# Per-image semaphore clearing shared among four engines, with the handle list and some long lines laid out again

A Trainium2 kernel in raw Bass, reviewed for correctness before it was run.

## The reference

~~~python
import numpy as np
import jax
import jax.numpy as jnp
def _softmax(x, axis=-1):
    return jax.nn.softmax(x, axis=axis)
def _gelu(x):
    return jax.nn.gelu(x, approximate=True)
def _silu(x):
    return jax.nn.silu(x)
def _sigmoid(x):
    return jax.nn.sigmoid(x)
def _layernorm(x, axis=-1, eps=1e-5):
    m = jnp.mean(x, axis=axis, keepdims=True)
    v = jnp.var(x, axis=axis, keepdims=True)
    return (x - m) / jnp.sqrt(v + eps)
def _scatter_add(tgt, idx, src, axis=0):
    return tgt.at[idx].add(src)
def _segment_sum(src, seg, n):
    return jax.ops.segment_sum(src, seg, n)
kernel_name = 'mk_vit_tower_cls_d1_tok_img256_2c6c84'
def setup_inputs(seed: int = 0):
    np.random.seed(seed)
    _w = jnp.asarray
    def _rec_inputs():
        import jax
        import jax.numpy as jnp
        _rk = jax.random.key(seed)
        x = (-0.000392918 + 0.999932 * jax.random.normal(jax.random.fold_in(_rk, 1), (2, 64, 64, 256), jnp.float32))
        cls_tok = 0.02 * jax.random.normal(jax.random.fold_in(_rk, 5), (1, 1, 256), jnp.float32)
        return x, cls_tok
    x, cls_tok = _rec_inputs()
    def _L0_tok_setup():
        import jax, jax.numpy as jnp
        import numpy as np
        from jax import lax
        BN_EPS = 1e-05
        key = jax.random.key(seed)
        ks = jax.random.split(key, 9)
        B, H, W, C = (16, 64, 64, 256)
        return {'x': jax.random.normal(ks[0], (B, H, W, C), dtype=jnp.float32), 'bn_gamma': jax.random.uniform(ks[1], (C,), dtype=jnp.float32, minval=0.5, maxval=1.5), 'bn_beta': jax.random.normal(ks[2], (C,), dtype=jnp.float32) * 0.1, 'bn_mean': jax.random.normal(ks[3], (C,), dtype=jnp.float32) * 0.1, 'bn_var': jax.random.uniform(ks[4], (C,), dtype=jnp.float32, minval=0.5, maxval=1.5), 'conv_w': jax.random.normal(ks[5], (C, 1, 3, 3), dtype=jnp.float32) * (1.0 / 3.0), 'conv_b': jax.random.normal(ks[6], (C,), dtype=jnp.float32) * 0.1, 'lin_w': jax.random.normal(ks[7], (C, C), dtype=jnp.float32) * (1.0 / np.sqrt(C)), 'lin_b': jax.random.normal(ks[8], (C,), dtype=jnp.float32) * 0.1}
    _L0_tok_all = _L0_tok_setup()
    _L0_tok_in = {k: v for k, v in _L0_tok_all.items() if k in ('bn_gamma', 'bn_beta', 'bn_mean', 'bn_var', 'conv_w', 'conv_b', 'lin_w', 'lin_b', )}
    del _L0_tok_all
    def _L0_attn_setup():
        import jax, jax.numpy as jnp
        import numpy as np
        key = jax.random.key(seed)
        ks = jax.random.split(key, 4)
        B, S, D = (4, 4096, 256)
        x = jax.random.normal(ks[0], (B, S, D), dtype=jnp.float32)
        Wq = jax.random.normal(ks[1], (D, D), dtype=jnp.float32) * 0.02
        Wk = jax.random.normal(ks[2], (D, D), dtype=jnp.float32) * 0.02
        Wv = jax.random.normal(ks[3], (D, D), dtype=jnp.float32) * 0.02
        bq = jnp.zeros((D,), dtype=jnp.float32)
        bk = jnp.zeros((D,), dtype=jnp.float32)
        bv = jnp.zeros((D,), dtype=jnp.float32)
        return {'x': x, 'Wq': Wq, 'bq': bq, 'Wk': Wk, 'bk': bk, 'Wv': Wv, 'bv': bv}
    _L0_attn_all = _L0_attn_setup()
    _L0_attn_in = {k: v for k, v in _L0_attn_all.items() if k in ('Wq', 'bq', 'Wk', 'bk', 'Wv', 'bv', )}
    del _L0_attn_all
    def _L0_ffn_setup():
        import math
        import jax, jax.numpy as jnp
        import numpy as np
        CAPACITY_FACTOR = 1.25
        key = jax.random.key(seed)
        ks = jax.random.split(key, 5)
        B, L, D, F, E = (8, 8192, 256, 1024, 8)
        h = jax.random.normal(ks[0], (B, L, D), dtype=jnp.float32)
        gate_w = jax.random.normal(ks[1], (D, E), dtype=jnp.float32) * 0.02
        gate_b = jnp.zeros((E,), dtype=jnp.float32)
        w1 = jax.random.normal(ks[2], (E, D, F), dtype=jnp.float32) * (1.0 / math.sqrt(D))
        b1 = jnp.zeros((E, F), dtype=jnp.float32)
        w2 = jax.random.normal(ks[3], (E, F, D), dtype=jnp.float32) * (1.0 / math.sqrt(F))
        b2 = jnp.zeros((E, D), dtype=jnp.float32)
        return {'h': h, 'gate_w': gate_w, 'gate_b': gate_b, 'w1': w1, 'b1': b1, 'w2': w2, 'b2': b2}
    _L0_ffn_all = _L0_ffn_setup()
    _L0_ffn_in = {k: v for k, v in _L0_ffn_all.items() if k in ('gate_w', 'gate_b', 'w1', 'b1', 'w2', 'b2', )}
    del _L0_ffn_all
    return {
        "x": x,
        "cls_tok": cls_tok,
        "L0_tok_bn_gamma": _L0_tok_in["bn_gamma"],
        "L0_tok_bn_beta": _L0_tok_in["bn_beta"],
        "L0_tok_bn_mean": _L0_tok_in["bn_mean"],
        "L0_tok_bn_var": _L0_tok_in["bn_var"],
        "L0_tok_conv_w": _L0_tok_in["conv_w"],
        "L0_tok_conv_b": _L0_tok_in["conv_b"],
        "L0_tok_lin_w": _L0_tok_in["lin_w"],
        "L0_tok_lin_b": _L0_tok_in["lin_b"],
        "L0_attn_Wq": _L0_attn_in["Wq"],
        "L0_attn_bq": _L0_attn_in["bq"],
        "L0_attn_Wk": _L0_attn_in["Wk"],
        "L0_attn_bk": _L0_attn_in["bk"],
        "L0_attn_Wv": _L0_attn_in["Wv"],
        "L0_attn_bv": _L0_attn_in["bv"],
        "L0_ffn_gate_w": _L0_ffn_in["gate_w"],
        "L0_ffn_gate_b": _L0_ffn_in["gate_b"],
        "L0_ffn_w1": _L0_ffn_in["w1"],
        "L0_ffn_b1": _L0_ffn_in["b1"],
        "L0_ffn_w2": _L0_ffn_in["w2"],
        "L0_ffn_b2": _L0_ffn_in["b2"],
    }
def reference(x, cls_tok, L0_tok_bn_gamma, L0_tok_bn_beta, L0_tok_bn_mean, L0_tok_bn_var, L0_tok_conv_w, L0_tok_conv_b, L0_tok_lin_w, L0_tok_lin_b, L0_attn_Wq, L0_attn_bq, L0_attn_Wk, L0_attn_bk, L0_attn_Wv, L0_attn_bv, L0_ffn_gate_w, L0_ffn_gate_b, L0_ffn_w1, L0_ffn_b1, L0_ffn_w2, L0_ffn_b2):
    import jax
    import jax.numpy as jnp
    def _L0_tok_ref(x, bn_gamma, bn_beta, bn_mean, bn_var, conv_w, conv_b, lin_w, lin_b):
        import jax, jax.numpy as jnp
        import numpy as np
        from jax import lax
        BN_EPS = 1e-05
        x = jnp.transpose(x, (0, 3, 1, 2))
        B, C, H, W = x.shape
        scale = bn_gamma / jnp.sqrt(bn_var + BN_EPS)
        shift = bn_beta - bn_mean * scale
        xn = x * scale[None, :, None, None] + shift[None, :, None, None]
        y = lax.conv_general_dilated(xn, conv_w, window_strides=(1, 1), padding='SAME', feature_group_count=C, dimension_numbers=('NCHW', 'OIHW', 'NCHW')) + conv_b[None, :, None, None]
        y = jnp.transpose(y.reshape(B, C, H * W), (0, 2, 1))
        return jnp.einsum('bnc,dc->bnd', y, lin_w) + lin_b
    def _L0_attn_ref(x, Wq, bq, Wk, bk, Wv, bv):
        import jax, jax.numpy as jnp
        import numpy as np
        Q = jnp.einsum('bsd,de->bse', x, Wq) + bq
        K = jnp.einsum('bsd,de,->bse'.replace(',->', '->'), x, Wk) + bk
        V = jnp.einsum('bsd,de->bse', x, Wv) + bv
        scale = 1.0 / jnp.sqrt(jnp.asarray(Q.shape[-1], dtype=jnp.float32))
        scores = jnp.einsum('bqd,bkd->bqk', Q, K) * scale
        weights = jax.nn.softmax(scores, axis=-1)
        return jnp.einsum('bqk,bkd->bqd', weights, V)
    def _L0_ffn_ref(h, gate_w, gate_b, w1, b1, w2, b2):
        import math
        import jax, jax.numpy as jnp
        import numpy as np
        CAPACITY_FACTOR = 1.25
        B, L, D = h.shape
        E = gate_w.shape[1]
        T = B * L
        C = max(1, math.ceil(CAPACITY_FACTOR * T / E))
        x = h.reshape(T, D)
        logits = x @ gate_w + gate_b
        probs = jax.nn.softmax(logits, axis=-1)
        idx = jnp.argmax(probs, axis=-1)
        prb = jnp.take_along_axis(probs, idx[:, None], axis=1)[:, 0]
        one_hot = jax.nn.one_hot(idx, E, dtype=jnp.float32)
        pos = (jnp.cumsum(one_hot, axis=0) * one_hot).sum(-1).astype(jnp.int32) - 1
        kept = pos < C
        pos_safe = jnp.where(kept, pos, C)
        buf = jnp.zeros((E, C, D), dtype=h.dtype).at[idx, pos_safe].set(x, mode='drop')
        hmid = jax.nn.relu(jnp.einsum('ecd,edf->ecf', buf, w1) + b1[:, None, :])
        ybuf = jnp.einsum('ecf,efd->ecd', hmid, w2) + b2[:, None, :]
        pos_g = jnp.minimum(pos, C - 1)
        y_tok = ybuf[idx, pos_g] * (prb * kept)[:, None]
        y = y_tok.reshape(B, L, D)
        y = jnp.nan_to_num(y, nan=0.0, posinf=10000.0, neginf=-10000.0)
        return y
    h = _L0_tok_ref(x, L0_tok_bn_gamma, L0_tok_bn_beta, L0_tok_bn_mean, L0_tok_bn_var, L0_tok_conv_w, L0_tok_conv_b, L0_tok_lin_w, L0_tok_lin_b)
    h = jnp.concatenate([jnp.broadcast_to(cls_tok, (h.shape[0], 1, h.shape[2])), h], axis=1)
    h = h + _L0_attn_ref(_layernorm(h, axis=-1), L0_attn_Wq, L0_attn_bq, L0_attn_Wk, L0_attn_bk, L0_attn_Wv, L0_attn_bv)
    h = h + _L0_ffn_ref(_layernorm(h, axis=-1), L0_ffn_gate_w, L0_ffn_gate_b, L0_ffn_w1, L0_ffn_b1, L0_ffn_w2, L0_ffn_b2)
    return h
_drawn_inputs = setup_inputs
def setup_inputs(seed=0):
    import zlib
    import numpy as np
    out = dict(_drawn_inputs(seed))
    spreads = {'L0_attn_bq': (0.0, 0.8),
     'L0_attn_bk': (0.0, 2.0),
     'L0_attn_bv': (0.0, 0.1),
     'L0_ffn_gate_b': (0.0, 0.1),
     'L0_ffn_b1': (0.0, 0.635),
     'L0_ffn_b2': (0.0, 0.448)}
    factors = {'cls_tok': 172.677, 'L0_attn_Wq': 6.379, 'L0_attn_Wk': 7.384}
    for name, (base, spread) in spreads.items():
        noise = np.random.default_rng([zlib.crc32(name.encode()), seed]).standard_normal(out[name].shape)
        drawn = base * np.exp(spread * noise) if base else spread * noise
        out[name] = jnp.asarray(drawn.astype(out[name].dtype))
    for name, factor in factors.items():
        out[name] = (out[name] * factor).astype(out[name].dtype)
    return out
~~~

## The kernel before

This version passed the check below.

Parts that the change does not touch are left out, as marked.

~~~python
import concourse.bass as bass
from concourse import mybir
F32, F16, I32 = mybir.dt.float32, mybir.dt.float16, mybir.dt.int32
ALU, ACT, AX = mybir.AluOpType, mybir.ActivationFunctionType, mybir.AxisListType
B, IMG, D, E, F = 2, 64, 256, 8, 1024
P = 128
NP = IMG * IMG
N = NP + 1
T = B * N
DC, FC = D // P, F // P
CAP = -(-5 * T // (4 * E))
GT = -(-CAP // P)
STRIDE = GT * P
QB = 512
NQB = NP // QB
SUB = QB // P
KT = NP // P + 1
LAST = KT - 1
NT = LAST
KEYED = 256
ROWS8 = QB // IMG
UPPER = 3
PW = IMG + 2
VW = D + 1
ROW = 2 * D + 1
A_SCALE, P_SCALE, TOP = 2.0 ** 10, 2.0 ** 14, 2.0 ** 13
NONE = T
BIG = float(2 ** 20)
EPS = 1e-5
class Names:
    pass
def semaphores(nc, names):
    return [nc.alloc_semaphore(n) for n in names.split()]
def clear(nc, s):
    with nc.Block() as block:
        @block.gpsimd
        def _(pool):
            for handle in s.handles:
                pool.sem_clear(handle)
def setup(nc, g, a):
    s = Names()
    s.w_in, s.qkv_in, s.vec_in, s.c_made, s.w0_max, s.w0_red, s.sc_made, s.w0_hi = semaphores(
        nc, "w_in qkv_in vec_in c_made w0_max w0_red sc_made w0_hi")
    W = (a["L0_attn_Wq"], a["L0_attn_Wk"], a["L0_attn_Wv"])
    with nc.Block() as block:
        @block.sync
        def _(sp):
            for i in range(3):
                sp.dma_start(g.w_raw[:, i], W[i].rearrange("(c p) e -> p c e", p=P)).then_inc(s.qkv_in, 16)
            sp.dma_start(g.lin_t[:], a["lin_wT"].rearrange("(c p) d -> p c d", p=P)).then_inc(s.w_in, 16)
            sp.dma_start(g.gate_w[:], a["L0_ffn_gate_w"].rearrange("(c p) e -> p c e", p=P)).then_inc(s.w_in, 16)
            sp.dma_start(g.taps[:], a["conv_taps"].rearrange("(c p) k -> p c k", p=P)).then_inc(s.w_in, 16)
            for dst, n in ((g.lin_b, "L0_tok_lin_b"), (g.bv, "L0_attn_bv"), (g.gate_b, "L0_ffn_gate_b")):
                sp.dma_start(dst[:], a[n].rearrange("(a n) -> a n", a=1).to_broadcast((P, a[n].shape[0])))\
                    .then_inc(s.w_in, 16)
            sp.wait_ge(s.c_made, 1)
            sp.dma_start(g.table.rearrange("(p n) a -> p (n a)", p=P), g.none_i[:]).then_inc(s.w_in, 16)
            sp.dma_start(g.rows[T:T + 1, :], g.zrow[0:1, :]).then_inc(s.w_in, 16)
            sp.wait_ge(s.w_in, 16 * 8)
        @block.gpsimd
        def _(pool):
            pool.memset(g.ones[:], 1.0)
            pool.memset(g.none_f[:], float(NONE))
            pool.memset(g.zrow[:], 0.0)
            pool.memset(g.ident[:], 0.0)
            pool.memset(g.expo[:], -0.5)
            pool.memset(g.carry[:], 0.0)
            pool.memset(g.ones16[:], 1.0)
            pool.iota(g.iota_i[:], [[P, SUB]], base=0, channel_multiplier=1)
            pool.iota(g.weight_i[:], [[0, SUB], [-1, E]], base=E, channel_multiplier=0)
            pool.iota(g.base_i[:], [[0, SUB], [STRIDE, E]], base=-1, channel_multiplier=0)
            pool.drain()
            pool.affine_select(out=g.ident[:], in_=g.ident[:], compare_op=ALU.not_equal, fill=1.0, base=0,
                               pattern=[[-1, P]], channel_multiplier=1)
            pool.affine_select(out=g.upper[:], in_=g.ones16[:], compare_op=ALU.is_ge, fill=0.0, base=0,
                               pattern=[[1, P]], channel_multiplier=-1)
            pool.tensor_copy(g.none_i[:], g.none_f[:])
            pool.tensor_copy(g.tok_f[:], g.iota_i[:])
            pool.tensor_copy(g.weight[:], g.weight_i[:])
            pool.tensor_copy(g.slot0[:], g.base_i[:])
            pool.drain().then_inc(s.c_made, 1)
            pool.wait_ge(s.w0_max, 1)
            pool.partition_all_reduce(g.mx[:, 0:6], g.mx[:, 0:6], P, bass.bass_isa.ReduceOp.max).then_inc(s.w0_red, 1)
            pool.wait_ge(s.sc_made, 1)
            pool.tensor_tensor(g.bn_r[:], g.bn_v[:], g.expo[:, 0:DC], ALU.pow)
# ... lines 86 to 149 left out
def tokenizer(nc, g, a, b, s):
# ... lines 151 to 168 left out
    with nc.Block() as block:
        @block.sync
        def _(sp):
            def load(i, k):
                wait(sp, s.xn, i - 1)
                load_strip(g, a, sp, b, i, k, s.x_in[k])
            def store(i):
                wait(sp, s.h_made, i + 1)
                sp.dma_start(g.h_res[b, bass.ds(i * QB, QB), :].rearrange("(t p) d -> p t d", p=P), g.h[:])\
                    .then_inc(s.h_out, 16)
            with sp.Fori(1, NQB // 2) as r:
                load(r * 2, 0)
                load(r * 2 + 1, 1)
            with sp.Fori(0, NQB) as i:
                store(i)
            sp.wait_ge(s.h_out, 16 * NQB)
        @block.scalar
        def _(act):
            nc.scalar.activation(g.warm[:], g.ones[:, 0:1], ACT.Exp)
            act.wait_ge(s.cleared, 1)
            def padded(r, k):
                wait(act, s.x_in[k], r * 16)
                for c in range(DC):
                    nc.scalar.activation(xp[:, c, bass.ds(r * (2 * ROWS8) + (k * ROWS8 + 1), ROWS8), 1:1 + IMG],
                                         g.x_in[:, k, c].rearrange("p (r w) -> p r w", w=IMG), ACT.Identity,
                                         scale=g.bn_s[:, c:c + 1], bias=g.bn_h[:, c:c + 1])
                act.drain().then_inc(s.xn, 1)
            def start(i, k):
                act.wait_ge(s.upper, i + 1)
                wait(act, s.lin, i - 1)
                for c in range(DC):
                    mm = nc.scalar.activation(g.y_t[:, k, c], ps[:, 6 + c], ACT.Identity, bias=g.vecs[:, 4, c:c + 1])
# ... lines 201 to 212 left out
            def high(i, k):
                act.wait_ge(s.aT, i + 1)
                wait(act, s.proj, i * 6 - 5)
                nc.scalar.activation(g.a_hi[:, k], ps[:, 2:4], ACT.Copy, scale=A_SCALE).then_inc(s.a_hi, 1)
            def project(i):
                for m in range(6):
                    act.wait_ge(s.proj, i * 6 + m + 2)
                    act.wait_ge(s.p_lo, i * 6 + m + 1)
                    bias = g.bqk[:, m // 2, m % 2:m % 2 + 1] if m < 4 else 0.0
                    nc.scalar.activation(g.p_f[:, m % 2], ps[:, 4 + m % 2], ACT.Identity,
                                         scale=g.ratio[:, m // 2:m // 2 + 1], bias=bias)
                    act.drain().then_inc(s.p_f, 1)
                    out, src = projected(m, i, (g.q_hi, g.k_hi, g.v_hi))
                    nc.scalar.activation(out, src, ACT.Copy).then_inc(s.p_hi, 1)
            def one(i, k, stages):
                if "a" in stages and not (isinstance(i, int) and i == 0):
# ... lines 229 to 235 left out
        def _(pool):
            def root(i):
                pool.wait_ge(s.var, i + 1)
                pool.tensor_tensor(g.rstd[:], g.var[:], g.expo[:, 0:SUB], ALU.pow).then_inc(s.rstd, 1)
            def low(i):
                for m in range(6):
                    pool.wait_ge(s.p_hi, i * 6 + m + 1)
                    out, src = projected(m, i, (g.q_lo, g.k_lo, g.v_lo))
                    hi, _ = projected(m, i, (g.q_hi, g.k_hi, g.v_hi))
                    pool.tensor_tensor(out, src, hi, ALU.subtract).then_inc(s.p_lo, 1)
            def one(i, k, stages):
                if "c" in stages:
# ... lines 248 to 253 left out
        def _(pe):
            def upper(i):
                pe.wait_ge(s.xn, i + 1)
                wait(pe, s.started, i)
                for c in range(DC):
                    for tap in range(UPPER):
                        last = nc.tensor.matmul(ps[:, 6 + c], g.t_diag[:, c, tap], under(c, i, tap),
                                                start=tap == 0, stop=tap == UPPER - 1)
                last.then_inc(s.upper, 1)
            def linear(i, k):
                pe.wait_ge(s.y_t, i + 1)
                wait(pe, s.h_made, i)
                for t in range(SUB):
                    for c in range(DC):
                        last = nc.tensor.matmul(ps[:, t // 2, (t % 2) * D:(t % 2 + 1) * D],
                                                g.y_t[:, k, c, t * P:(t + 1) * P], g.lin_t[:, c],
                                                start=c == 0, stop=c == DC - 1)
                last.then_inc(s.lin, 1)
            def turn(i):
                pe.wait_ge(s.a, i + 1)
# ... lines 274 to 539 left out
def ep_pool_root(nc, g, s, pool, n, np_, nt):
    pool.wait_ge(s.var2, n + 1)
    pool.tensor_tensor(g.rstd[0:np_, 0:nt], g.var[0:np_, 0:nt], g.expo[0:np_, 0:nt], ALU.pow).then_inc(s.rstd2, 1)
def ep_norm(nc, g, s, dve, n, np_, nt):
    dve.wait_ge(s.rstd2, n + 1)
    for t in range(nt):
        nc.vector.tensor_scalar(g.row[0:np_, t, 0:D], g.row[0:np_, t, D:2 * D], g.mv[0:np_, t, 0:1],
                                g.rstd[0:np_, t:t + 1], ALU.subtract, ALU.mult)
    dve.drain().then_inc(s.z, 1)
def ep_turn(nc, g, s, pe, n, c, np_, nt):
    pe.wait_ge(s.z, n + 1)
    if c:
        pe.wait_ge(s.z_t, n * DC + c)
    for t in range(nt):
        last = nc.tensor.transpose(g.ps[:, 7, t * P:t * P + np_], g.row[0:np_, t, c * P:(c + 1) * P],
                                   g.ident[0:np_, 0:np_])
    last.then_inc(s.zT, 1)
def ep_columns(nc, g, s, act, n, c, np_, nt):
    act.wait_ge(s.zT, n * DC + c + 1)
    src = g.ps[:, 7, 0:nt * P] if np_ == P else g.ps[:, 7, 0:np_]
    nc.scalar.activation(g.z_t[:, c, 0:nt * P] if np_ == P else g.z_t[:, c, 0:np_], src, ACT.Copy).then_inc(s.z_t, 1)
def ep_logits(nc, g, s, pe, n, np_, nt):
    pe.wait_ge(s.z_t, n * DC + DC)
    for t in range(nt):
        for c in range(DC):
            last = nc.tensor.matmul(g.ps[0:np_, 7, t * E:(t + 1) * E], g.z_t[:, c, t * P:t * P + np_], g.gate_w[:, c],
                                    start=c == 0, stop=c == DC - 1)
    last.then_inc(s.logits, 1)
def ep_exp(nc, g, s, act, n, np_, nt):
    act.wait_ge(s.l_sub, n + 1)
    nc.scalar.activation(g.r_e[0:np_, 0:nt], g.r_l[0:np_, 0:nt], ACT.Exp).then_inc(s.l_exp, 1)
def ep_route(nc, g, s, dve, n, np_, nt):
    v = nc.vector
    l, e, key, oh = (x[0:np_, 0:nt] for x in (g.r_l, g.r_e, g.r_k, g.r_oh))
    m, d, k = (x[0:np_, 0:nt] for x in (g.r_m, g.r_d, g.r_x))
    wide = lambda x: x.unsqueeze(2).to_broadcast((np_, nt, E))
    dve.wait_ge(s.logits, n + 1)
    v.tensor_tensor(l, g.ps[0:np_, 7, 0:nt * E].rearrange("p (t e) -> p t e", e=E),
                    g.gate_b[0:np_].unsqueeze(1).to_broadcast((np_, nt, E)), ALU.add)
# ... lines 579 to 581 left out
    v.tensor_tensor(l, l, wide(m), ALU.subtract)
    dve.drain().then_inc(s.l_sub, 1)
    dve.wait_ge(s.l_exp, n + 1)
    v.reduce_max(m, e, axis=AX.X)
    v.reduce_sum(d, e, axis=AX.X)
# ... lines 587 to 595 left out
    v.tensor_tensor(oh, key, wide(k), ALU.is_equal)
    dve.drain().then_inc(s.routed, 1)
def ep_prefix(nc, g, s, pe, n, np_, nt):
    pe.wait_ge(s.routed, n + 1)
    for t in range(nt):
        out = g.ps[0:np_, 7, 64 + t * E:64 + (t + 1) * E]
# ... lines 602 to 604 left out
    for t in range(nt):
        last = nc.tensor.matmul(g.ps[:, 7, 128:128 + E], g.ones16[0:np_, :], g.r_oh[0:np_, t], start=t == 0,
                                stop=t == nt - 1)
    last.then_inc(s.prefix, 1)
def ep_slots(nc, g, s, dve, n, np_, nt):
    v = nc.vector
    c, d = g.r_l[0:np_, 0:nt], g.r_e[0:np_, 0:nt]
    dve.wait_ge(s.prefix, n + 1)
    if isinstance(n, int) and n == 0:
        v.memset(g.idx_f[:], BIG)
# ... lines 615 to 633 left out
    v.tensor_scalar(g.tok_f[:], g.tok_f[:], float(QB if np_ == P else 1), None, ALU.add)
    dve.drain().then_inc(s.slots, 1)
def ep_pool_table(nc, g, s, pool, n, nt):
    pool.wait_ge(s.slots, n + 1)
    settle(g, pool)
    for t in range(nt):
# ... lines 640 to 642 left out
def attention(nc, g, a, b, s):
# ... lines 644 to 667 left out
    with nc.Block() as block:
        @block.sync
        def _(sp):
            def rows(n):
                return bass.ds((n - 1) * QB + 1, QB)
            def load(n):
                sp.wait_ge(s.o, n)
                sp.dma_start(g.hb[:], g.h_res[b, bass.ds((n - 1) * QB, QB), :].rearrange("(t p) d -> p t d", p=P))\
                    .then_inc(s.h_in, 16)
            def store(n):
                sp.wait_ge(s.o, n + 1)
                sp.dma_start(a["out"][b, rows(n), :].rearrange("(t p) d -> p t d", p=P), g.row[:, :, D:2 * D])\
                    .then_inc(s.o_out, 16)
                sp.wait_ge(s.routed, n + 1)
                sp.dma_start(g.rows[bass.ds(b * N + (n - 1) * QB + 1, QB), :].rearrange("(t p) d -> p t d", p=P),
                             g.row[:]).then_inc(s.r_out, 16)
            load(1)
            sp.dma_start(a["out"][b, 0:1, :], g.row[0:1, 0, D:2 * D]).then_inc(s.o_out, 16)
            sp.wait_ge(s.routed, 1)
            sp.dma_start(g.rows[bass.ds(b * N, 1), :], g.row[0:1, 0]).then_inc(s.r_out, 16)
            with sp.Fori(2, NQB + 1) as n:
                load(n)
                store(n - 1)
            sp.wait_ge(s.pv, NQB * NT)
            expert_weights(nc, g, a, sp, 0, s.early)
            for k in range(2):
                load_strip(g, a, sp, (b + 1) % B, k, k, s.early)
            store(NQB)
            sp.wait_ge(s.early, 64)
            sp.wait_ge(s.o_out, 16 * (NQB + 1))
            sp.wait_ge(s.r_out, 16 * (NQB + 1))
        @block.gpsimd
        def _(pool):
            def subtract(j, t):
                x = g.panel[:, t]
                pool.tensor_tensor(x, x, g.m[:], ALU.subtract).then_inc(s.sub, 1)
            def one(j, scores, values, n):
                def bias(m):
                    pool.wait_ge(s.h_in, m * 16)
                    for t in range(SUB):
                        pool.tensor_tensor(g.hb[:, t], g.hb[:, t], g.bv[:], ALU.add)
                    pool.drain().then_inc(s.hb, 1)
                if not values:
                    if n is not None:
# ... lines 712 to 723 left out
        def _(act):
            nc.scalar.activation(g.warm[:], g.ones[:, 0:1], ACT.Exp)
            def weights(j, t, k):
                i = (j - 1) * NT + t
                act.wait_ge(s.sub, i + 1)
                x = g.panel[:, t]
                nc.scalar.activation(x, x, ACT.Exp, scale=g.score[:])
                act.drain()
                if not (isinstance(i, int) and i <= 2):
                    act.wait_ge(s.pv, before(i, t))
                    settle(g, act)
                nc.scalar.activation(g.ph[:, k], x, ACT.Copy, scale=P_SCALE).then_inc(s.p_hi2, 1)
            def keep(j, t, k):
                act.wait_ge(s.qk, j * NT + t + 1)
                if not (isinstance(j, int) and j == 0):
                    act.wait_ge(s.p_lo2, (j - 1) * NT + t + 1)
                settle(g, act)
                nc.scalar.activation(g.panel[:, t], ps[:, 4 + k], ACT.Copy).then_inc(s.kept, 1)
            def one(j, scores, values, n):
                if values:
                    weights(j, 0, 0)
                def body(t, k):
                    if values and not (isinstance(t, int) and t == NT - 1):
                        weights(j, t + 1, (k + 1) % 3)
                    if scores:
                        keep(j, t, k)
                if n is None:
                    steps = {5: lambda: cls_weights(nc, g, s, act)}
                else:
                    steps = {4: lambda: ep_columns(nc, g, s, act, n, 0, *size(n)),
                             6: lambda: ep_columns(nc, g, s, act, n, 1, *size(n)),
                             8: lambda: ep_exp(nc, g, s, act, n, *size(n))}
                if scores or values:
                    keys_loop(act, body, steps)
                else:
                    for step in steps.values():
                        step()
                if scores:
                    act.wait_ge(s.m_ps, j + 1)
                    nc.scalar.activation(g.m[:], ps[:, 7], ACT.Copy).then_inc(s.m, 1)
                    act.wait_ge(s.ck_sub, j + 1)
                    nc.scalar.activation(g.ck_new[:], g.ck_d[:], ACT.Exp, scale=g.score[:]).then_inc(s.ck_exp, 1)
            rounds(act, one)
        @block.vector
        def _(dve):
            def low(j, t, k):
                dve.wait_ge(s.p_hi2, (j - 1) * NT + t + 1)
                nc.vector.scalar_tensor_tensor(out=g.pl[:, k], in0=g.panel[:, t], scalar=P_SCALE, in1=g.ph[:, k], op0=ALU.mult, op1=ALU.subtract).then_inc(s.p_lo2, 1)
            def largest(j, t):
                dve.wait_ge(s.kept, j * NT + t + 1)
                nc.vector.tensor_tensor(g.r[:], g.r[:], g.panel[:, t], ALU.max)
                dve.drain().then_inc(s.maxed, 1)
            def one(j, scores, values, n):
                if n is None:
                    cls_largest(nc, g, s, dve)
                elif isinstance(n, int) and n == 0:
                    dve.wait_ge(s.c_pv, 1)
                else:
                    dve.wait_ge(s.pv, n * NT)
                if n is not None:
                    ep_evacuate(nc, g, s, dve, n, *size(n))
                if values:
                    low(j, 0, 0)
                    dve.wait_ge(s.ck_exp, j)
                    nc.vector.tensor_copy(g.ck_w[:], g.ck_new[:])
                if scores:
                    wait(dve, s.r_t, j)
                    nc.vector.memset(g.r[:], -3.0e38)
                    dve.drain()
                def body(t, k):
                    if values and not (isinstance(t, int) and t == NT - 1):
                        low(j, t + 1, (k + 1) % 3)
                    if scores:
                        largest(j, t)
                if n is None:
                    steps = {1: lambda: cls_top(nc, g, s, dve), 4: lambda: cls_subtract(nc, g, s, dve),
                             6: lambda: cls_low(nc, g, s, dve)}
                else:
                    steps = {1: lambda: (ep_class_value(nc, g, s, dve, n, *size(n)),
                                         ep_stats(nc, g, s, dve, n, *size(n))),
                             2: lambda: ep_norm(nc, g, s, dve, n, *size(n)),
                             8: lambda: ep_route(nc, g, s, dve, n, *size(n)),
                             10: lambda: ep_slots(nc, g, s, dve, n, *size(n))}
                if scores or values:
                    keys_loop(dve, body, steps)
                else:
                    for step in steps.values():
                        step()
                if scores:
                    dve.wait_ge(s.ck_made, j + 1)
                    nc.vector.reduce_sum(g.ck_s[:], ps[:, 7, KEYED:KEYED + 2 * SUB].rearrange("p (u h) -> p u h", h=2),
                                         axis=AX.X)
                    dve.drain().then_inc(s.ck_read, 1)
                    dve.wait_ge(s.r_t, j + 1)
                    nc.vector.reduce_max(g.mq[:], ps[:, 7].rearrange("p (t q) -> p t q", q=P), axis=AX.X)
                    dve.drain()
                    nc.vector.tensor_tensor(g.mq[:], g.mq[:], g.ck_s[:], ALU.max)
                    dve.drain()
                    for t in range(SUB):
                        nc.vector.tensor_scalar(g.diag[:, t * P:(t + 1) * P], g.ident[:], g.mq[:, t:t + 1], None,
                                                ALU.mult)
                    dve.drain().then_inc(s.diag, 1)
                    nc.vector.tensor_tensor(g.ck_d[:], g.ck_s[:], g.mq[:], ALU.subtract).then_inc(s.ck_sub, 1)
            rounds(dve, one)
        @block.tensor
        def _(pe):
            def score(j, t, k):
                i = j * NT + t
                queries, keys = bass.ds(j * QB, QB), bass.ds(t * P, P)
                wait(pe, s.kept, before(i, t))
                products(nc, ps[:, 4 + k], [(g.k_hi[:, c, keys], g.k_lo[:, c, keys], g.q_hi[:, c, queries],
                                             g.q_lo[:, c, queries]) for c in range(DC)]).then_inc(s.qk, 1)
            def class_key(j):
                for u in range(SUB):
                    out, m = ps[:, 7, KEYED + 2 * u:KEYED + 2 * u + 2], 0
                    for c in range(DC):
                        for part in (g.q_hi, g.q_lo):
                            mm = nc.tensor.matmul(out, part[:, c, bass.ds(j * QB + u * P, P)], g.c_k[:, c],
                                                  start=m == 0, stop=m == 2 * DC - 1)
                            m += 1
                mm.then_inc(s.ck_made, 1)
            def value(j, t, k):
                i = (j - 1) * NT + t
                first, last = isinstance(t, int) and t == 0, isinstance(t, int) and t == NT - 1
                pe.wait_ge(s.p_lo2, i + 1)
                if first:
                    pe.wait_ge(s.freed, j)
                v, vl = g.v_hi[:, t], g.v_lo[:, t]
                for u in range(SUB):
# ... lines 853 to 855 left out
                    mm = nc.tensor.matmul(ps[:, u, 0:VW], g.pl[:, k, q], v, start=False, stop=last)
                mm.then_inc(s.pv, 1)
            def one(j, scores, values, n, next_scores):
                def body(t, k):
# ... lines 860 to 863 left out
                    if scores and isinstance(t, int) and t == NT - 2:
                        pe.wait_ge(s.maxed, (j + 1) * NT)
                        pe.wait_ge(s.ck_read, j + 1)
                        if n is not None:
                            pe.wait_ge(s.slots, n + 1)
                        for u in range(SUB):
                            mm = nc.tensor.transpose(ps[:, 7, u * P:(u + 1) * P], g.r[:, u * P:(u + 1) * P],
                                                     g.ident[:])
                        mm.then_inc(s.r_t, 1)
                if n is None:
                    cls_scores(nc, g, s, pe)
# ... lines 875 to 883 left out
                def route_end():
                    pe.wait_ge(s.routed, n + 1)
                    if scores:
                        class_key(j)
# ... lines 888 to 895 left out
                if scores:
                    pe.wait_ge(s.diag, j + 1)
                    nc.tensor.matmul(ps[:, 7], g.ones[:], g.diag[:], start=True, stop=True).then_inc(s.m_ps, 1)
                if next_scores:
                    score(j + 1, 1, 1)
# ... lines 901 to 908 left out
FIRST = CAP // P // 3 * P
GROUPS = ((0, FIRST), (FIRST, QB), (FIRST + QB, CAP - FIRST - QB))
assert GROUPS[-1][1] <= QB
NG = len(GROUPS)
PAIR = 2
TILES = tuple(-(-w // P) for _, w in GROUPS)
PG = PAIR * NG
ROUNDS = E // PAIR
# ... lines 917 to 959 left out
def first_expert(nc, g, a, f):
    s = Names()
    s.f0_in, s.f0_max, s.f0_red, s.f0_sc, s.f0_hi = semaphores(nc, "f0_in f0_max f0_red f0_sc f0_hi")
    with nc.Block() as block:
        @block.sync
# ... lines 965 to 983 left out
        def _(pool):
            pool.wait_ge(f.ids[0], 16)
            gather_rows(g, pool, 0, f.got[0])
            pool.wait_ge(s.f0_max, 1)
            pool.partition_all_reduce(g.f_mx[:, 0], g.f_mx[:, 0], P, bass.bass_isa.ReduceOp.max).then_inc(s.f0_red, 1)
            for i in (1, 2):
                pool.wait_ge(f.ids[i], 16)
# ... lines 991 to 1253 left out
class Arena:
    def __init__(self, words, at):
        self.words, self.at = words, at
    def take(self, shape, dt):
# ... lines 1258 to 1270 left out
def tower(nc, a):
    g = Names()
    g.w_hi = nc.alloc_sbuf_tensor("w_hi", [P, 3, DC, D], F16)
    g.w_lo = nc.alloc_sbuf_tensor("w_lo", [P, 3, DC, D], F16)
    g.lin_t = nc.alloc_sbuf_tensor("lin_t", [P, DC, D], F32)
    g.gate_w = nc.alloc_sbuf_tensor("gate_w", [P, DC, E], F32)
    g.taps = nc.alloc_sbuf_tensor("taps", [P, DC, 9], F32)
    g.vecs = nc.alloc_sbuf_tensor("vecs", [P, 8, DC], F32)
    g.lin_b = nc.alloc_sbuf_tensor("lin_b", [P, D], F32)
    g.bv = nc.alloc_sbuf_tensor("bv", [P, D], F32)
    g.gate_b = nc.alloc_sbuf_tensor("gate_b", [P, E], F32)
    g.mx = nc.alloc_sbuf_tensor("mx", [P, 6], F32)
    g.sc = nc.alloc_sbuf_tensor("sc", [P, 6], F32)
    g.isc = nc.alloc_sbuf_tensor("isc", [P, 6], F32)
    g.ratio = nc.alloc_sbuf_tensor("ratio", [P, 3], F32)
    g.score = nc.alloc_sbuf_tensor("score", [P, 1], F32)
    g.bqk = nc.alloc_sbuf_tensor("bqk", [P, 2, DC], F32)
    g.bn_v = nc.alloc_sbuf_tensor("bn_v", [P, DC], F32)
    g.bn_r = nc.alloc_sbuf_tensor("bn_r", [P, DC], F32)
    g.bn_s = nc.alloc_sbuf_tensor("bn_s", [P, DC], F32)
    g.bn_h = nc.alloc_sbuf_tensor("bn_h", [P, DC], F32)
    g.ones = nc.alloc_sbuf_tensor("ones", [P, P], F32)
    g.ones16 = nc.alloc_sbuf_tensor("ones16", [P, P], F16)
    g.upper = nc.alloc_sbuf_tensor("upper", [P, P], F16)
    g.ident = nc.alloc_sbuf_tensor("ident", [P, P], F32)
    g.expo = nc.alloc_sbuf_tensor("expo", [P, SUB], F32)
    g.carry = nc.alloc_sbuf_tensor("carry", [P, E], F32)
    g.t_diag = nc.alloc_sbuf_tensor("t_diag", [P, DC, UPPER, P], F32)
    g.warm = nc.alloc_sbuf_tensor("warm", [P, 1], F32)
    g.tok_f = nc.alloc_sbuf_tensor("tok_f", [P, SUB], F32)
    g.tok_i = nc.alloc_sbuf_tensor("tok_i", [P, SUB], I32)
    g.weight = nc.alloc_sbuf_tensor("weight", [P, SUB, E], F32)
    g.slot0 = nc.alloc_sbuf_tensor("slot0", [P, SUB, E], F32)
    g.st = nc.alloc_sbuf_tensor("st", [P, SUB, 6], F32)
    g.mv = nc.alloc_sbuf_tensor("mv", [P, SUB, 2], F32)
    g.var = nc.alloc_sbuf_tensor("var", [P, SUB], F32)
    g.rstd = nc.alloc_sbuf_tensor("rstd", [P, SUB], F32)
    g.rs = nc.alloc_sbuf_tensor("rs", [P, SUB], F32)
    g.r_l = nc.alloc_sbuf_tensor("r_l", [P, SUB, E], F32)
    g.r_e = nc.alloc_sbuf_tensor("r_e", [P, SUB, E], F32)
    g.r_k = nc.alloc_sbuf_tensor("r_k", [P, SUB, E], F32)
    g.r_oh = nc.alloc_sbuf_tensor("r_oh", [P, SUB, E], F16)
    g.r_m = nc.alloc_sbuf_tensor("r_m", [P, SUB], F32)
    g.r_d = nc.alloc_sbuf_tensor("r_d", [P, SUB], F32)
    g.r_x = nc.alloc_sbuf_tensor("r_x", [P, SUB], F32)
    g.idx_f = nc.alloc_sbuf_tensor("idx_f", [P, SUB], F32)
    g.idx_i = nc.alloc_sbuf_tensor("idx_i", [P, SUB], I32)
    g.c_m = nc.alloc_sbuf_tensor("c_m", [P, 1], F32)
    g.c_m1 = nc.alloc_sbuf_tensor("c_m1", [P, 1], F32)
    g.c_hb = nc.alloc_sbuf_tensor("c_hb", [P, 1, D], F32)
    g.c_q = nc.alloc_sbuf_tensor("c_q", [P, DC, 2], F16)
    g.c_k = nc.alloc_sbuf_tensor("c_k", [P, DC, 2], F16)
    g.c_v = nc.alloc_sbuf_tensor("c_v", [P, D], F32)
    g.ck_s = nc.alloc_sbuf_tensor("ck_s", [P, SUB], F32)
    g.ck_d = nc.alloc_sbuf_tensor("ck_d", [P, SUB], F32)
    g.ck_new = nc.alloc_sbuf_tensor("ck_new", [P, SUB], F32)
    g.ck_w = nc.alloc_sbuf_tensor("ck_w", [P, SUB], F32)
    g.ck_c = nc.alloc_sbuf_tensor("ck_c", [P, SUB], F32)
    g.c_s = nc.alloc_sbuf_tensor("c_s", [P, KT], F32)
    g.c_hi = nc.alloc_sbuf_tensor("c_hi", [P, KT + 1], F16)
    g.c_lo = nc.alloc_sbuf_tensor("c_lo", [P, KT + 1], F16)
    g.mq = nc.alloc_sbuf_tensor("mq", [P, SUB], F32)
    words = 48300
    g.arena = nc.alloc_sbuf_tensor("arena", [P, words], F32)
    g.ps = nc.alloc_psum_tensor("ps", [P, 8, 512], F32)
# ... lines 1336 to 1356 left out
    g.ph = blocks.take([P, 3, QB], F16)
    g.pl = blocks.take([P, 3, QB], F16)
    g.r = blocks.take([P, QB], F32)
    g.m = blocks.take([P, QB], F32)
    g.z_t = blocks.take([P, DC, QB], F32)
    g.diag = g.z_t[:, 0]
    mixture = Arena(g.arena, 0)
    g.w1_raw = mixture.take([P, DC, F], F32)
    g.w2_raw = mixture.take([P, FC, D], F32)
    g.w1_hi = mixture.take([P, PAIR, DC, F], F16)
    g.w1_lo = mixture.take([P, PAIR, DC, F], F16)
    g.w2_hi = mixture.take([P, PAIR, FC, D], F16)
    g.w2_lo = mixture.take([P, PAIR, FC, D], F16)
    g.b1 = mixture.take([P, PAIR, FC], F32)
    g.b2 = mixture.take([P, PAIR, D], F32)
    g.tok = mixture.take([P, 3, SUB, ROW], F32)
    g.x_hi = mixture.take([P, 2, DC, QB], F16)
    g.x_lo = mixture.take([P, 2, DC, QB], F16)
    g.hf = mixture.take([P, 3, QB], F32)
    g.hh = mixture.take([P, 3, QB], F16)
    g.hl = mixture.take([P, 3, QB], F16)
    g.y = mixture.take([P, SUB, D], F32)
    g.sign = mixture.take([P, SUB, D], F32)
    g.finite = mixture.take([P, SUB, D], I32)
    g.res = mixture.take([P, 2, SUB, D], F32)
    g.ids = mixture.take([P, PAIR * NG, SUB], I32)
    g.f_mx = mixture.take([P, PAIR, 3], F32)
    g.f_sc = mixture.take([P, PAIR, 3], F32)
    g.f_isc = mixture.take([P, PAIR, 3], F32)
    g.f_in = mixture.take([P, PAIR, 1], F32)
    g.f_out = mixture.take([P, PAIR, 1], F32)
    first = Arena(g.arena, strips.at)
    g.w_raw = first.take([P, 3, DC, D], F32)
    g.zrow = first.take([P, ROW], F32)
    g.iota_i = first.take([P, SUB], I32)
    g.weight_i = first.take([P, SUB, E], I32)
    g.base_i = first.take([P, SUB, E], I32)
    g.none_f = first.take([P, E * STRIDE // P], F32)
    g.none_i = first.take([P, E * STRIDE // P], I32)
    assert max(first.at, blocks.at, mixture.at) <= words, (kept.at, strips.at, first.at, blocks.at, mixture.at)
    g.table = nc.dram_tensor("slot_tokens", [E * STRIDE, 1], I32, kind="Internal").ap()
    g.rows = nc.dram_tensor("token_rows", [T + 1, ROW], F32, kind="Internal").ap()
    g.h_res = nc.dram_tensor("residual_rows", [B, NP, D], F32, kind="Internal").ap()
    setup(nc, g, a)
    class_row(nc, g, a)
    s = Names()
    (s.cleared, s.x_in0, s.x_in1, s.xn, s.y_t, s.lin, s.h_made, s.h_out, s.var, s.rstd, s.a, s.aT, s.a_hi, s.a_lo,
     s.proj, s.p_f, s.p_hi, s.p_lo, s.early, s.upper, s.started, s.hb, s.o, s.var2, s.rstd2, s.z, s.zT, s.z_t,
     s.logits, s.l_sub, s.l_exp,
     s.routed, s.prefix, s.slots, s.o_out, s.r_out, s.h_in, s.sub, s.m, s.m_ps, s.p_hi2, s.p_lo2, s.pv, s.qk,
     s.kept, s.maxed, s.r_t, s.diag, s.settled, s.c_qk, s.c_maxed, s.c_turned, s.c_top, s.c_spread, s.c_sub,
     s.c_high, s.c_low, s.c_pv, s.freed, s.ck_made, s.ck_read, s.ck_sub, s.ck_exp) = \
        s.handles = semaphores(
            nc, "cleared x_in0 x_in1 xn y_t lin h_made h_out var rstd a aT a_hi a_lo "
                "proj p_f p_hi p_lo early upper started hb o var2 rstd2 "
                "z zT z_t logits l_sub l_exp routed prefix slots o_out r_out h_in sub m m_ps p_hi2 p_lo2 pv qk "
                 "kept maxed r_t diag settled c_qk c_maxed c_turned c_top c_spread c_sub c_high c_low c_pv freed ck_made ck_read ck_sub ck_exp")
    s.x_in, g.settled = (s.x_in0, s.x_in1), s.settled
    s.tab, = semaphores(nc, "tab")
    with nc.Fori(0, B) as b:
        clear(nc, s)
        s.tab0 = b * (16 * (SUB * NQB + 1))
        tokenizer(nc, g, a, b, s)
        attention(nc, g, a, b, s)
    f = Names()
    (f.f_w, f.w_max, f.w_red, f.w_sc, f.w_high, f.w_low, f.turned, f.x_high, f.x_low, f.l1, f.relu, f.h_high,
     f.h_low, f.l2, f.y_made, f.y_done) = semaphores(
        nc, "f_w w_max w_red w_sc w_high w_low turned x_high x_low l1 relu h_high h_low l2 y_made y_done")
    f.ids = semaphores(nc, "ids0 ids1 ids2 ids3 ids4 ids5")
    f.got, f.put = semaphores(nc, "got0 got1 got2"), semaphores(nc, "put0 put1")
    first_expert(nc, g, a, f)
    experts(nc, g, a, f)
_INS = ["xT", "cls_tok", "L0_tok_bn_gamma", "L0_tok_bn_beta", "L0_tok_bn_mean", "L0_tok_bn_var", "conv_taps",
        "L0_tok_conv_b", "lin_wT", "L0_tok_lin_b", "L0_attn_Wq", "L0_attn_bq", "L0_attn_Wk", "L0_attn_bk",
        "L0_attn_Wv", "L0_attn_bv", "L0_ffn_gate_w", "L0_ffn_gate_b", "L0_ffn_w1", "L0_ffn_b1", "L0_ffn_w2",
        "L0_ffn_b2"]
def kernel(**inputs):
    import numpy as _np
    import concourse.bacc as _bacc
    from concourse.bass_utils import run_bass_kernel_spmd as _run
    laid = {k: _np.asarray(v) for k, v in inputs.items()}
    laid["xT"] = laid["x"].reshape(B, NP, D).transpose(0, 2, 1)
    laid["conv_taps"] = laid["L0_tok_conv_w"].reshape(D, 9)
    laid["lin_wT"] = laid["L0_tok_lin_w"].T
    nc = _bacc.Bacc("TRN2", target_bir_lowering=False, num_devices=1)
    arrays, a = {}, {}
    for name in _INS:
        arrays[f"in_{name}"] = _np.ascontiguousarray(laid[name])
        a[name] = nc.dram_tensor(f"in_{name}", arrays[f"in_{name}"].shape, F32, kind="ExternalInput").ap()
    a["out"] = nc.dram_tensor("out_tokens", (B, N, D), F32, kind="ExternalOutput").ap()
    tower(nc, a)
    r = _run(nc, [arrays], core_ids=[0])
    return r.results[0]["out_tokens"]
~~~

## The change

Each trip of the image loop starts by zeroing the 63 semaphores that the tokenizer and attention blocks count on. The Pool engine used to do this alone, one instruction after another. The new version deals the handles out in strides of four to Pool, Vector, Scalar and Tensor, so the clears run side by side and the loop head gets shorter. The handle tuple, the name string, one Vector call and an assertion are also reformatted with no intended change of meaning.

~~~diff
--- before.py
+++ after.py
@@ -34,10 +34,22 @@
 def clear(nc, s):
     with nc.Block() as block:
         @block.gpsimd
         def _(pool):
-            for handle in s.handles:
+            for handle in s.handles[0::4]:
                 pool.sem_clear(handle)
+        @block.vector
+        def _(dve):
+            for handle in s.handles[1::4]:
+                dve.sem_clear(handle)
+        @block.scalar
+        def _(act):
+            for handle in s.handles[2::4]:
+                act.sem_clear(handle)
+        @block.tensor
+        def _(pe):
+            for handle in s.handles[3::4]:
+                pe.sem_clear(handle)
 def setup(nc, g, a):
     s = Names()
     s.w_in, s.qkv_in, s.vec_in, s.c_made, s.w0_max, s.w0_red, s.sc_made, s.w0_hi = semaphores(
         nc, "w_in qkv_in vec_in c_made w0_max w0_red sc_made w0_hi")
@@ -767,9 +779,10 @@
         @block.vector
         def _(dve):
             def low(j, t, k):
                 dve.wait_ge(s.p_hi2, (j - 1) * NT + t + 1)
-                nc.vector.scalar_tensor_tensor(out=g.pl[:, k], in0=g.panel[:, t], scalar=P_SCALE, in1=g.ph[:, k], op0=ALU.mult, op1=ALU.subtract).then_inc(s.p_lo2, 1)
+                nc.vector.scalar_tensor_tensor(out=g.pl[:, k], in0=g.panel[:, t], scalar=P_SCALE, in1=g.ph[:, k],
+                                               op0=ALU.mult, op1=ALU.subtract).then_inc(s.p_lo2, 1)
             def largest(j, t):
                 dve.wait_ge(s.kept, j * NT + t + 1)
                 nc.vector.tensor_tensor(g.r[:], g.r[:], g.panel[:, t], ALU.max)
                 dve.drain().then_inc(s.maxed, 1)
@@ -1392,26 +1405,25 @@
     g.weight_i = first.take([P, SUB, E], I32)
     g.base_i = first.take([P, SUB, E], I32)
     g.none_f = first.take([P, E * STRIDE // P], F32)
     g.none_i = first.take([P, E * STRIDE // P], I32)
-    assert max(first.at, blocks.at, mixture.at) <= words, (kept.at, strips.at, first.at, blocks.at, mixture.at)
+    assert max(first.at, blocks.at, mixture.at) <= words
     g.table = nc.dram_tensor("slot_tokens", [E * STRIDE, 1], I32, kind="Internal").ap()
     g.rows = nc.dram_tensor("token_rows", [T + 1, ROW], F32, kind="Internal").ap()
     g.h_res = nc.dram_tensor("residual_rows", [B, NP, D], F32, kind="Internal").ap()
     setup(nc, g, a)
     class_row(nc, g, a)
     s = Names()
-    (s.cleared, s.x_in0, s.x_in1, s.xn, s.y_t, s.lin, s.h_made, s.h_out, s.var, s.rstd, s.a, s.aT, s.a_hi, s.a_lo,
-     s.proj, s.p_f, s.p_hi, s.p_lo, s.early, s.upper, s.started, s.hb, s.o, s.var2, s.rstd2, s.z, s.zT, s.z_t,
-     s.logits, s.l_sub, s.l_exp,
-     s.routed, s.prefix, s.slots, s.o_out, s.r_out, s.h_in, s.sub, s.m, s.m_ps, s.p_hi2, s.p_lo2, s.pv, s.qk,
-     s.kept, s.maxed, s.r_t, s.diag, s.settled, s.c_qk, s.c_maxed, s.c_turned, s.c_top, s.c_spread, s.c_sub,
-     s.c_high, s.c_low, s.c_pv, s.freed, s.ck_made, s.ck_read, s.ck_sub, s.ck_exp) = \
-        s.handles = semaphores(
-            nc, "cleared x_in0 x_in1 xn y_t lin h_made h_out var rstd a aT a_hi a_lo "
-                "proj p_f p_hi p_lo early upper started hb o var2 rstd2 "
-                "z zT z_t logits l_sub l_exp routed prefix slots o_out r_out h_in sub m m_ps p_hi2 p_lo2 pv qk "
-                 "kept maxed r_t diag settled c_qk c_maxed c_turned c_top c_spread c_sub c_high c_low c_pv freed ck_made ck_read ck_sub ck_exp")
+    (s.cleared, s.x_in0, s.x_in1, s.xn, s.y_t, s.lin, s.h_made, s.h_out, s.var, s.rstd, s.a, s.aT, s.a_hi,
+     s.a_lo, s.proj, s.p_f, s.p_hi, s.p_lo, s.early, s.upper, s.started, s.hb, s.o, s.var2, s.rstd2, s.z, s.zT,
+     s.z_t, s.logits, s.l_sub, s.l_exp, s.routed, s.prefix, s.slots, s.o_out, s.r_out, s.h_in, s.sub, s.m,
+     s.m_ps, s.p_hi2, s.p_lo2, s.pv, s.qk, s.kept, s.maxed, s.r_t, s.diag, s.settled, s.c_qk, s.c_maxed,
+     s.c_turned, s.c_top, s.c_spread, s.c_sub, s.c_high, s.c_low, s.c_pv, s.freed, s.ck_made, s.ck_read,
+     s.ck_sub, s.ck_exp) = s.handles = semaphores(
+        nc, "cleared x_in0 x_in1 xn y_t lin h_made h_out var rstd a aT a_hi a_lo proj p_f p_hi p_lo early upper "
+            "started hb o var2 rstd2 z zT z_t logits l_sub l_exp routed prefix slots o_out r_out h_in sub m m_ps "
+            "p_hi2 p_lo2 pv qk kept maxed r_t diag settled c_qk c_maxed c_turned c_top c_spread c_sub c_high "
+            "c_low c_pv freed ck_made ck_read ck_sub ck_exp")
     s.x_in, g.settled = (s.x_in0, s.x_in1), s.settled
     s.tab, = semaphores(nc, "tab")
     with nc.Fori(0, B) as b:
         clear(nc, s)
~~~

## The check

The check is the build for the chip, then a run in the instruction-level simulator with its race detector on. The run must end, and the outputs must be finite and agree with the reference within bounds. The ways it can end:

A. it passes
B. a data race: two accesses to the same memory (SBUF, PSUM or DRAM) that nothing orders, a PSUM bank conflict among them
C. a semaphore race: a wait that different increments can meet, or an increment or clear that is not ordered with a wait and can change what the wait sees
D. deadlock or hang: instructions wait on each other for ever, whether the build finds the cycle, the simulator stops, or the run times out
E. NaN or inf turns up in an output or on the way
F. wrong values: finite, but they differ from the reference by more than the check allows
G. a read of memory that was never written or still holds another tile's data, or an access out of bounds
H. the build refuses the kernel: no space, an operand or instruction that the hardware rules do not allow, or a check of the builder such as low-precision accumulation
I. the chip stops the program with an error

## The review, before the run

**What really changes.** Only `clear` has new behaviour. The `scalar_tensor_tensor` call is the same call wrapped over two lines. The arena assertion keeps its condition and loses only its message. No address, bank, tile or numeric operation moves.

**Coverage of the handles.** The tuple holds 63 names, `cleared` to `ck_exp`. The strides `[0::4]`, `[1::4]`, `[2::4]` and `[3::4]` take 16, 16, 16 and 15 of them. They are disjoint and together complete, so no semaphore keeps an old count and none is cleared twice.

**Names against attributes.** The name string is now split at `upper `, `m_ps ` and `c_high `, and each piece but the last ends in a space, so no two names fuse. Read in order, the string matches the tuple: `... early upper started hb o ...`, `... m m_ps p_hi2 ...`, `... c_high c_low ...`. Both the tuple and `s.handles` are assigned from the one list. No semaphore is added.

**Clear against the previous trip's waits and increments.** This place deserves the least trust. On trip b=1 a clear must follow every wait and increment of the first trip's attention block.
- Before, Pool's clears needed the other engines ordered before Pool. Now the reverse is needed too.
- `var2` is index 23, so Tensor clears it, while Pool waits on it in `pool.wait_ge(s.var2, n + 1)`.
- `slots` is index 33, so Vector clears it, while Pool and Tensor wait on it.
- `p_hi` is index 16, so Pool clears it, as before.
- No semaphore inside `clear` orders these accesses. The order must come from the end of the attention `nc.Block()`.
- The passing version shows that this end is a meeting of all engines. `clear` named only Pool, yet Scalar, Vector, Tensor and SP could not run into the tokenizer on old counts.
- The blocks also hand aliased arena buffers and PSUM banks among all engines with no other semaphore at block edges. A meeting of all engines orders Pool before Vector as well as Vector before Pool.

**Clear against the next block.** SP uses `wait(sp, s.xn, i - 1)`, and `xn` is index 3, cleared by Tensor. SP also waits on `h_made`, index 6, cleared by Scalar. SP is not named in the clear block in either version and was held at its end before. Each clear precedes its engine's arrival at that end, so the tokenizer sees zeros.

**DMA increments in flight.**
- SP drains `h_out`, `early`, `o_out` and `r_out` with explicit waits: `16 * NQB`, 64, and twice `16 * (NQB + 1)`.
- `x_in0` and `x_in1` receive three loads each, from `sp.Fori(1, NQB // 2)`. Scalar waits up to `r * 16` = 48.
- Pool waits for `h_in` at `m * 16`.
- `tab` stays out of the list and goes on counting through `s.tab0`. It is not cleared under an outstanding table write.

**Unawaited last increments.** Some engine increments at the end of a block may have no waiter. Pool clearing after other engines' increments already needed those engines to be finished at the block end. The remaining question is Pool's own last increments, such as `hb` or `sub`. Attention's Vector and Scalar consume them before that block ends.

**Build.** `sem_clear` must exist on Vector, Scalar and Tensor. It is a sequencer operation like `wait_ge`, which all of them have. No line shown here proves it, so a small risk of refusal remains.

**Deadlock.** The clears wait on nothing, and every wait and increment count is unchanged.

**Memory, numerics, bounds.** All untouched, and the arena size check still stands.

Chances: A 87%, B 1%, C 6%, D 1%, E 0.3%, F 0.7%, G 0.5%, H 3%, I 0.5%.

Forecast: A.

## The result

The version passed the check.

## Which parts matter

Each of these was run through the same check:

- the change without its part at lines 38 to 40 (from `for handle in s.handles:`) of the kernel before: passed the check
- the change without its part at lines 771 to 771 (from `nc.vector.scalar_tensor_tensor(out=g.pl[:, k], in0=g.panel[:, t], scal`) of the kernel before: passed the check
- the change without its part at lines 1403 to 1413 (from `(s.cleared, s.x_in0, s.x_in1, s.xn, s.y_t, s.lin, s.h_made, s.h_out, s`) of the kernel before: passed the check

## Why

**What the result settles.** The change passed whole. It also passed with each listed part left out: the split of the clears, the wrapped Vector call and the new tuple layout. No part is needed to repair another. The removal of the assertion's message has no separate run listed (not run alone).

**Coverage.** The tuple has 63 handles. The slices `s.handles[0::4]` to `s.handles[3::4]` take 16, 16, 16 and 15 of them, disjoint and complete.

A slice that skipped handles or a lost engine body would leave counts from the first image. For example, `pv` is index 42 and belongs to Scalar. `NQB` is 8 and `NT` is 32, so `sp.wait_ge(s.pv, NQB * NT)` needs 256. With the old count left in place, the second image's wait would be met by the first image's count and not by its own products (not run).

**Clear after the previous trip.** The split lets one engine clear what others signal and wait on.
- `slots`, index 33, is cleared by Vector, which increments it. Pool waits in `pool.wait_ge(s.slots, n + 1)` and Tensor waits on it too.
- `sub`, index 37, is cleared by Vector. Pool increments it and Scalar waits in `act.wait_ge(s.sub, i + 1)`.

Nothing inside `clear` orders these accesses. For `sub` attention's own chain does: Scalar raises `p_hi2` after its wait on `sub`, and Vector waits for `p_hi2` in `low`. For Pool's wait on `slots` no printed line does, so as far as the code shows the order comes from a block edge, such as the end of the attention `nc.Block()`, or from the back edge of `nc.Fori(0, B)`. The old version already needed the other engines' waits and increments to precede Pool's clears. The new one also needs the accesses of Pool and of every other engine to precede the clears on Vector, Scalar and Tensor. The pass with the race detector on shows that these directions are ordered as well.

**Clear before the next block.** Here no back edge helps; in the printed code only the edge between the clear block and the tokenizer's block stands between. `xn`, index 3, is cleared by Tensor, then incremented by Scalar in `act.drain().then_inc(s.xn, 1)` and waited on by SP in `wait(sp, s.xn, i - 1)`. SP is not named in `clear` in either version, and both passed, so that block edge holds engines that have no body in the clear block.

Moving these clears into the tokenizer's own bodies would remove that order. Scalar could then increment `xn` before Tensor zeroed it, and a count would be lost (not run).

**DMA counts.** A clear must not meet a late DMA increment. SP waits for `h_out` at `16 * NQB`, for `early` at 64, and for `o_out` and `r_out` at `16 * (NQB + 1)`. `tab` stays outside the handle list and goes on counting through `s.tab0`. Had it been added, the clear would have broken that offset (not run).

**Names.** Each piece of the new string but the last ends in a space. Without the one after `upper`, `upper` and `started` would fuse, 62 handles would meet 63 targets, and the unpacking would fail in Python (not run).

**Not settled.** The code of `nc.Block` and of the loop edge is not shown. Whether the attention block's end or the back edge orders the clears after the previous trip cannot be told apart. No timing is given, so the saving at the loop head is unmeasured.

## On a chip

The pass leaves open whether the block end also waits on silicon for each engine's last increments to fire before another engine clears that semaphore, since the instructions it emits are not shown. The Trainium skill's page "PSUM — Partial Sum Buffer" says that a sequencer-only instruction waits only for earlier instructions to be dispatched, not completed, so this rests on what the block end does. Nothing shown gives the time saved on a chip.

## The review in hindsight

The forecast was right. The deciding step was "The order must come from the end of the attention `nc.Block()`", joined to the observation that the old version needed engines without a body in `clear` to be held at the end of that block.

There is one real flaw. The review says of `hb` and `sub` that "Attention's Vector and Scalar consume them before that block ends". For `sub` the line is shown, `act.wait_ge(s.sub, i + 1)`, but no printed line waits on `hb`, so that half was assumed. `hb` is index 21: Pool increments it and Vector now clears it.

The doubt over whether the other engines accept `sem_clear` was fairly marked as open, and the build has now answered it.

## What to carry to other kernels

When semaphore clears are moved to other engines, list for each handle who increments it, who waits on it and who now clears it, then name what orders the clear after the old uses and before the new ones. An order that held for one clearing engine is needed in more directions once several clear. Check that the split covers every handle exactly once, and keep out any semaphore that goes on counting across trips, as `tab` does here.
